# Hand-written drain of the first layer's chunk pipeline on the scalar, vector and tensor engines

A Trainium2 kernel in raw Bass, reviewed for correctness before it was run.

## The reference

~~~python
import numpy as np
import jax
import jax.numpy as jnp
def _softmax(x, axis=-1):
    return jax.nn.softmax(x, axis=axis)
def _gelu(x):
    return jax.nn.gelu(x, approximate=True)
def _silu(x):
    return jax.nn.silu(x)
def _sigmoid(x):
    return jax.nn.sigmoid(x)
def _layernorm(x, axis=-1, eps=1e-05):
    m = jnp.mean(x, axis=axis, keepdims=True)
    v = jnp.var(x, axis=axis, keepdims=True)
    return (x - m) / jnp.sqrt(v + eps)
def _scatter_add(tgt, idx, src, axis=0):
    return tgt.at[idx].add(src)
def _segment_sum(src, seg, n):
    return jax.ops.segment_sum(src, seg, n)
kernel_name = 'mk_adj_ffn_d1_adj_r2_c44228'
def setup_inputs(seed: int=0):
    np.random.seed(seed)
    _w = jnp.asarray
    def _rec_inputs():
        import jax
        import jax.numpy as jnp
        _gk = jax.random.key(seed)
        x = -0.0001546 + 1 * jax.random.normal(jax.random.fold_in(_gk, 1), (128, 128, 128), jnp.float32)
        _a = jax.random.bernoulli(jax.random.fold_in(_gk, 2), 0.125, (128, 128))
        _a = jnp.logical_or(_a, jnp.swapaxes(_a, -1, -2))
        _a = jnp.logical_or(_a, jnp.eye(128, dtype=bool))
        _af = _a.astype(jnp.float32)
        _af = _af * jax.random.uniform(jax.random.fold_in(_gk, 3), (128, 128), jnp.float32, 0.05, 0.999927)
        adj = _af
        return (x, adj)
    x, adj = _rec_inputs()
    def _L0_gnn_setup():
        import jax, jax.numpy as jnp
        import numpy as np
        B, N, D = (2048, 128, 128)
        key = jax.random.key(seed)
        ks = jax.random.split(key, 6)
        return {'label': jax.random.normal(ks[0], (B, N, D), dtype=jnp.float32), 'adj_in': jax.random.uniform(ks[1], (N, N), dtype=jnp.float32), 'adj_out': jax.random.uniform(ks[2], (N, N), dtype=jnp.float32), 'edge_bias': jnp.zeros((N, D), dtype=jnp.float32), 'gate_weight': jax.random.normal(ks[3], (D, 1), dtype=jnp.float32) * (6.0 / (D + 1)) ** 0.5, 'bias_gate': jnp.zeros((N, 1), dtype=jnp.float32), 'out_edge_bias': jnp.zeros((N, D), dtype=jnp.float32), 'out_gate_weight': jax.random.normal(ks[4], (D, 1), dtype=jnp.float32) * (6.0 / (D + 1)) ** 0.5, 'out_bias_gate': jnp.zeros((N, 1), dtype=jnp.float32), 'loop_gate': jax.random.normal(ks[5], (D, 1), dtype=jnp.float32) * (6.0 / (D + 1)) ** 0.5}
    _L0_gnn_all = _L0_gnn_setup()
    _L0_gnn_in = {k: v for k, v in _L0_gnn_all.items() if k in ('edge_bias', 'gate_weight', 'bias_gate', 'out_edge_bias', 'out_gate_weight', 'out_bias_gate', 'loop_gate')}
    del _L0_gnn_all
    def _L0_ffn_setup():
        import jax, jax.numpy as jnp
        import numpy as np
        TOP_K = 2
        key = jax.random.key(seed)
        ks = jax.random.split(key, 4)
        B, L, D, H, E = (8, 2048, 128, 512, 8)
        s = 0.02
        return {'x': jax.random.normal(ks[0], (B, L, D), jnp.float32), 'Wg': jax.random.normal(ks[1], (D, E), jnp.float32) * s, 'bg': jnp.zeros((E,), jnp.float32), 'W1': jax.random.normal(ks[2], (E, D, H), jnp.float32) * s, 'b1': jnp.zeros((E, H), jnp.float32), 'W2': jax.random.normal(ks[3], (E, H, D), jnp.float32) * s, 'b2': jnp.zeros((E, D), jnp.float32)}
    _L0_ffn_all = _L0_ffn_setup()
    _L0_ffn_in = {k: v for k, v in _L0_ffn_all.items() if k in ('Wg', 'bg', 'W1', 'b1', 'W2', 'b2')}
    del _L0_ffn_all
    return {'x': x, 'adj': adj, 'L0_gnn_edge_bias': _L0_gnn_in['edge_bias'], 'L0_gnn_gate_weight': _L0_gnn_in['gate_weight'], 'L0_gnn_bias_gate': _L0_gnn_in['bias_gate'], 'L0_gnn_out_edge_bias': _L0_gnn_in['out_edge_bias'], 'L0_gnn_out_gate_weight': _L0_gnn_in['out_gate_weight'], 'L0_gnn_out_bias_gate': _L0_gnn_in['out_bias_gate'], 'L0_gnn_loop_gate': _L0_gnn_in['loop_gate'], 'L0_ffn_Wg': _L0_ffn_in['Wg'], 'L0_ffn_bg': _L0_ffn_in['bg'], 'L0_ffn_W1': _L0_ffn_in['W1'], 'L0_ffn_b1': _L0_ffn_in['b1'], 'L0_ffn_W2': _L0_ffn_in['W2'], 'L0_ffn_b2': _L0_ffn_in['b2']}
def reference(x, adj, L0_gnn_edge_bias, L0_gnn_gate_weight, L0_gnn_bias_gate, L0_gnn_out_edge_bias, L0_gnn_out_gate_weight, L0_gnn_out_bias_gate, L0_gnn_loop_gate, L0_ffn_Wg, L0_ffn_bg, L0_ffn_W1, L0_ffn_b1, L0_ffn_W2, L0_ffn_b2):
    import jax
    import jax.numpy as jnp
    def _L0_gnn_ref(label, adj_in, adj_out, edge_bias, gate_weight, bias_gate, out_edge_bias, out_gate_weight, out_bias_gate, loop_gate):
        import jax, jax.numpy as jnp
        import numpy as np
        B, N, D = (2048, 128, 128)
        h = label
        origin = jax.lax.stop_gradient(jnp.where(adj_in <= 0, adj_in, 1.0))
        h_in = jnp.einsum('mn,bnd->bmd', origin * adj_in, h)
        in_gate = jnp.einsum('bnd,do->bno', h, gate_weight) + bias_gate
        msg_in = (h_in + edge_bias) * jax.nn.sigmoid(in_gate)
        h_out = jnp.einsum('mn,bnd->bmd', origin.T * adj_out, h)
        out_gate = jnp.einsum('bnd,do->bno', h, out_gate_weight) + out_bias_gate
        msg_out = (h_out + out_edge_bias) * jax.nn.sigmoid(out_gate)
        lp_gate = jnp.einsum('bnd,do->bno', h, loop_gate)
        msg_loop = h * jax.nn.sigmoid(lp_gate)
        return jax.nn.relu(msg_in + msg_out + msg_loop)
    def _L0_ffn_ref(x, Wg, bg, W1, b1, W2, b2):
        import jax, jax.numpy as jnp
        import numpy as np
        TOP_K = 2
        B, L, D = x.shape
        E = W1.shape[0]
        xf = x.reshape(-1, D)
        gate_logits = xf @ Wg + bg
        top_w, top_i = jax.lax.top_k(gate_logits, TOP_K)
        top_w = jax.nn.softmax(top_w, axis=-1)
        w_dense = jnp.sum(jax.nn.one_hot(top_i, E, dtype=xf.dtype) * top_w[..., None], axis=1)
        out = jnp.zeros_like(xf)
        for e in range(E):
            h = jax.nn.gelu(xf @ W1[e] + b1[e], approximate=False)
            out = out + w_dense[:, e:e + 1] * (h @ W2[e] + b2[e])
        return out.reshape(B, L, D)
    x = x + _L0_gnn_ref(_layernorm(x, axis=-1), adj, adj, L0_gnn_edge_bias, L0_gnn_gate_weight, L0_gnn_bias_gate, L0_gnn_out_edge_bias, L0_gnn_out_gate_weight, L0_gnn_out_bias_gate, L0_gnn_loop_gate)
    x = x + _L0_ffn_ref(_layernorm(x, axis=-1), L0_ffn_Wg, L0_ffn_bg, L0_ffn_W1, L0_ffn_b1, L0_ffn_W2, L0_ffn_b2)
    return x
_drawn_inputs = setup_inputs
def setup_inputs(seed=0):
    import zlib
    import numpy as np
    out = dict(_drawn_inputs(seed))
    spreads = {'L0_gnn_edge_bias': (0.0, 0.555),
     'L0_gnn_bias_gate': (0.0, 0.628),
     'L0_gnn_out_edge_bias': (0.0, 0.557),
     'L0_gnn_out_bias_gate': (0.0, 0.628),
     'L0_ffn_bg': (0.0, 0.554),
     'L0_ffn_b1': (0.0, 0.8),
     'L0_ffn_b2': (0.0, 0.351)}
    factors = {'L0_ffn_W1': 4.59, 'L0_ffn_W2': 4.187}
    for name, (base, spread) in spreads.items():
        noise = np.random.default_rng([zlib.crc32(name.encode()), seed]).standard_normal(out[name].shape)
        drawn = base * np.exp(spread * noise) if base else spread * noise
        out[name] = jnp.asarray(drawn.astype(out[name].dtype))
    for name, factor in factors.items():
        out[name] = (out[name] * factor).astype(out[name].dtype)
    return out
~~~

## The kernel before

This version passed the check below.

Parts that the change does not touch are left out, as marked.

~~~python
from contextlib import ExitStack
import concourse.bass as bass
from concourse import mybir
F32 = mybir.dt.float32
F32R = mybir.dt.float32r
BF16 = mybir.dt.bfloat16
I32 = mybir.dt.int32
U32 = mybir.dt.uint32
ALU = mybir.AluOpType
ACT = mybir.ActivationFunctionType
AX_X = mybir.AxisListType.X
P = 128
G = 8
E = 8
EPS = 1e-5
RSQRT_SEED = float(0x5F3759DF)
TILE = 256
BLK = TILE // P
ROW = 2 * P + 4
W_AT, NEXT_AT, TOKEN_AT = 2 * P, 2 * P + 2, 2 * P + 3
PASSES = 2
NREG = PASSES * E
BIG = float(1 << 23)
class Turn:
# ... lines 25 to 35 left out
    def real(self):
        return not isinstance(self.index, int) or 0 <= self.index < self.total
def wait_turn(eng, sem, each, turn, more):
    value = turn.group * (each * turn.unroll) + (each * turn.step + more)
    if not isinstance(value, int) or value > 0:
        eng.wait_ge(sem, value)
def wait_slot(eng, sems, each, turn, more):
    ring = len(sems)
    s = turn.slot(ring)
    wait_turn(eng, sems[s], each, Turn(turn.group, (turn.step - s) // ring, turn.unroll // ring, 0), more)
class Own:
    def __init__(self, eng, sem):
        self.eng, self.sem, self.n = eng, sem, 0
    def __call__(self, ins):
        ins.then_inc(self.sem, 1)
        self.n += 1
        return self.n
    def sync(self, until=None):
        until = self.n if until is None else until
        if until > 0:
            self.eng.wait_ge(self.sem, until)
def program(nc, x, x_turned, adj, edges, gate_weights, gate_biases, Wg, bg, W1, W2, biases, out):
    N, NB, D = x.shape
    H = W1.shape[2]
    assert N == P and D == P and NB % (4 * G) == 0 and W1.shape[1] == E
    FC = H // P
    CHUNKS = NB // G
    TOKENS = NB * N
    NU = TOKENS // TILE + E - 2
    UNITS = PASSES * NU
    HIGH = (E - 2) * TOKENS
    NROWS = 2 * (E - 1) * TOKENS + 2 * TILE
    UA, UT = 4, 16
    WR, BR, GR, AHEAD = 2, 8, 16, 4
    EARLY = [2 * AHEAD, 3 * AHEAD]
    IN, BACK = 3, 2
    LATE = 1
    PART = CHUNKS - 4
    RING = 5
    assert CHUNKS % UA == 0 and E == 8 and NU <= P and 16 * NROWS < 1 << 24
    LAG = 6
    TURNS = CHUNKS + LAG
    CUT = NU // UT
    LOAD_SPANS = [(1, CUT), (CUT + 1, UNITS // UT)]
    BLANK = NROWS - 2 * TILE
    def unit_at(k):
        return Turn(k // UT, k % UT, UT, UNITS)
    ALL = 48 * (UNITS // 48 + 1)
    def unit(k):
        return Turn(0, k, ALL, UNITS)
    def bank_of_outputs(k):
        return 5 + 2 * (k + BACK) % 3
    def bank_of_rows(k):
        return 5 + (2 * (k - IN) + 1) % 3
    w_dram = nc.dram_tensor("w_split", (E, 2, P, 2 * H), F32).ap()
    rows = nc.dram_tensor("rows", (NROWS, ROW), F32).ap()
    out_rows = out.rearrange("b n d -> (b n) d")
    with ExitStack() as ctx:
        def sb(name, shape, dt=F32):
            return ctx.enter_context(nc.sbuf_tensor(name, list(shape), dt))
        def sem(name):
            return ctx.enter_context(nc.semaphore(name))
        bank = ctx.enter_context(nc.psum_tensor("bank", [P, 8, 512], F32))
        ident = sb("ident", [P, P])
        ident_r = sb("ident_r", [P, P], F32R)
        before = sb("before", [P, P], BF16)
        ones_b = sb("ones_b", [P, P], BF16)
        region = sb("region", [P, NREG, G], BF16)
        iota_i = sb("iota_i", [P, E], I32)
        iota_f = sb("iota_f", [P, E])
        node_i = sb("node_i", [P, 1], I32)
        node_f = sb("node_f", [P, 3])
        node_least = sb("node_least", [P, 3])
        token_of = sb("token_of", [P, NB], I32)
        slot_i = sb("slot_i", [P, BLK], I32)
        slot_f = sb("slot_f", [P, BLK])
        start_f = sb("start_f", [P, PASSES])
        keep = sb("keep", [P, NREG, G + 1])
        keep_c = sb("keep_c", [P, PASSES, E])
        adj_s = sb("adj_s", [P, P])
        adj_t = sb("adj_t", [P, P])
        tmp_m = sb("tmp_m", [P, 2, P])
        adj_in = sb("adj_in", [P, P])
        adj_out = sb("adj_out", [P, P])
        eb = sb("eb", [P, 2, P])
        eb_hi = sb("eb_hi", [P, 2, 4, P], F32R)
        eb_lo = sb("eb_lo", [P, 2, 4, P], F32R)
        gate_w = sb("gate_w", [P, 3])
        gate_wc = sb("gate_wc", [P, 3])
        mean_m = sb("mean_m", [P, P])
        gate_b = sb("gate_b", [P, 2])
        wg_s = sb("wg_s", [P, E])
        bg_s = sb("bg_s", [P, E])
        xs = sb("xs", [P, 4, G, D])
        hs = sb("hs", [P, 2, G, D])
        row = sb("row", [P, RING, G, ROW])
        row_i = row[:].bitcast(I32)
        x_t = sb("x_t", [P, 2, G, P])
        h2T = sb("h2T", [P, G, P])
        t_in = sb("t_in", [P, G, D])
        t_sum = sb("t_sum", [P, G, D])
# ... lines 137 to 294 left out
        N_CONST = 19
        block = ctx.enter_context(nc.Block())
        @block.sync
        def _(sp):
            def load_x(t):
                if t.real:
                    wait_turn(sp, s_x1, 1, t.back(4), 1)
                    b = t.index * G
                    sp.dma_start(xs[:, t.slot(4)], x[:, bass.ds(b, G), :]).then_inc(s_x[t.slot(4)], 16)
                    wait_turn(sp, s_gate, 1, t, -1)
                    sp.dma_start(x_t[:, t.slot(2)], x_turned[:, bass.ds(b, G), :]).then_inc(s_xt_in[t.slot(2)], 16)
# ... lines 306 to 317 left out
            def chunk_of(k):
                return Turn(k // UA, k % UA, UA, CHUNKS)
            def clear(first, until):
                for c in range(first, until):
                    sp.dma_start(rows[c * TOKENS:c * TOKENS + TILE].rearrange("(p j) k -> p j k", j=BLK),
                                 zero.unsqueeze(1).to_broadcast([P, BLK, ROW])).then_inc(s_blank, 16)
            load_x(chunk_of(0))
            sp.dma_start(adj_s[:], adj).then_inc(s_adjin, 16)
# ... lines 326 to 360 left out
            MOST = 16 * BLANK + 2 * E - 1
# ... lines 362 to 392 left out
            def biases_in(t, code_):
                if t.real:
# ... lines 395 to 397 left out
                    sp.dma_start(b_t[:, k], biases[bass.ds(new, 1)].rearrange("a p k -> (a p) k")).then_inc(s_bt[k], 16)
            def step(t, now, then, rows_too=True):
                if then is not None:
                    layer_in(t.on(1), then, 0)
                    biases_in(t.on(1), then)
                layer_in(t, now, 1)
                if rows_too:
                    rows_in(t.on(AHEAD), now)
            def first_pass(until):
                early = entries(PASSES, 0, AHEAD, MOST)
                least = entries(2 * PASSES + 1, 0, EARLY[0], CHUNKS - PART + 1, 1)
                for i in range(4):
                    sp.wait_ge(s_row[i], 16 * G * PART // 4)
                def ready(k):
                    if k == AHEAD:
# ... lines 413 to 420 left out
                for k in range(until):
# ... lines 422 to 424 left out
                    elif k + AHEAD == EARLY[0]:
                        sp.wait_ge(s_land, CHUNKS - PART + 1)
                    rows_in(unit_at(k + AHEAD), now[k])
            def between_passes(first, until):
                now = codes(first, NU - first)
                early = entries(PASSES + 1, 0, AHEAD, MOST)
# ... lines 431 to 442 left out
            def group(g, k):
                now = entries(k, g * UT - k * NU, UT + 1, MOST)
                for i in range(UT):
                    step(Turn(g, i, UT, UNITS), now[i], now[i + 1])
            def written_out(first, until):
                now = codes(first, until - first)
                for k in range(first, until):
# ... lines 450 to 461 left out
        def _(pool):
            own = Own(pool, s_pool)
            pool.memset(ident[:], 0.0).then_inc(s_const, 1)
            pool.memset(ones_b[:], 1.0).then_inc(s_const, 1)
            pool.memset(keep[:], 1.0).then_inc(s_const, 1)
            pool.memset(mean_m[:], 1.0 / D).then_inc(s_const, 1)
            pool.memset(zero, 0.0).then_inc(s_const, 1)
# ... lines 469 to 480 left out
            pool.affine_select(out=before[:], in_=ones_b[:], pattern=[[1, P]], compare_op=ALU.is_gt,
                               fill=0.0, base=0, channel_multiplier=-1).then_inc(s_const, 1)
            pool.memset(keep[:, :, 0:1], 0.0).then_inc(s_const, 1)
            pool.memset(keep_c[:, :, 0:1], 0.0).then_inc(s_const, 1)
            for e in range(1, E):
# ... lines 486 to 489 left out
            def scatter_rows(t):
                if t.real:
                    wait_turn(pool, s_slot, 1, t, 1)
                    wait_turn(pool, s_rw, 1, t, 1)
                    r = t.index % RING
                    landing = s_row[t.index % 4] if t.index < PART else s_late[t.index - PART]
# ... lines 496 to 534 left out
        def _(act):
# ... lines 536 to 538 left out
            act.dma_start(wg_s[:], Wg).then_inc(s_small, 16)
            act.dma_start(bg_s[:], bg.partition_broadcast(P)).then_inc(s_small, 16)
            def split_hi(k):
                act.wait_ge(s_wl[k], 16)
# ... lines 543 to 545 left out
            def gates(t):
                if t.real:
                    if isinstance(t.index, int) and t.index == 0:
                        act.wait_ge(s_small, 16 * 5)
                    wait_turn(act, s_gnorm, 1, t, 1)
                    wait_turn(act, s_tout, 2, t, -2)
                    for k in range(3):
                        bias = gate_b[:, k:k + 1] if k < 2 else 0.0
# ... lines 554 to 564 left out
            def loop_terms(t, k):
                if t.real:
                    wait_turn(act, s_tout, 2, t, k - 1)
                    for b in range(4 * k, 4 * k + 4):
                        last = act.activation(t_loop[:, b, :], hs[:, t.slot(2), b, :], ACT.Copy, scale=sig[:, t.slot(2), 2, b:b + 1])
                    last.then_inc(s_loop, 1)
            def norm1(t, turn_):
                if t.real:
                    wait_turn(act, s_norms, 1, turn_, 0)
                    wait_turn(act, s_prod, 2, t, -2)
                    wait_turn(act, s_tout, 2, t, -2)
                    for b in range(G):
                        last = act.activation(hs[:, t.slot(2), b, :], xs[:, t.slot(4), b, :], ACT.Identity,
                                              scale=rstd[:, 0, b:b + 1], bias=shift[:, 0, b:b + 1])
                        if b % 4 == 3:
                            last.then_inc(s_h, 1)
            def norm2(t, turn_):
                if t.real:
                    wait_turn(act, s_norms, 1, turn_, 0)
                    for b in range(G):
                        last = act.activation(row[:, t.index % RING, b, 0:P], row[:, t.index % RING, b, P:2 * P], ACT.Identity,
                                              scale=rstd[:, 1, b:b + 1], bias=shift[:, 1, b:b + 1])
                        if b % 4 == 3:
                            last.then_inc(s_h2, 1)
            def copy_t(t, s_from, s_done_, dst, s_free):
                if t.real:
                    wait_turn(act, s_free, 1, t, 0)
                    for k in range(2):
                        wait_turn(act, s_from, 2, t, k + 1)
                        act.activation(dst[:, 4 * k:4 * k + 4, :], ps_t[:, k], ACT.Copy).then_inc(s_done_, 1)
            def row_weights(t):
                if t.real:
                    wait_turn(act, s_margin, 1, t, 1)
                    act.activation(row[:, t.index % RING, :, W_AT], margin[:], ACT.Sigmoid)
                    act.activation(row[:, t.index % RING, :, W_AT + 1], margin[:], ACT.Sigmoid, scale=-1.0).then_inc(s_rw, 1)
            def turn(t):
                norm1(t.back(1), t)
                gates(t.back(1))
                times_in(t.back(2), [1])
                loop_terms(t.back(2), 0)
                norm2(t.back(4), t)
                loop_terms(t.back(2), 1)
                times_in(t.back(1), [0])
                copy_t(t.back(4), s_h2t_ps, s_h2t, h2T, s_logit)
                row_weights(t.back(5))
                if isinstance(t.index, int) and 1 <= t.index <= 4:
                    for k in range(2 * t.index - 2, 2 * t.index):
                        split_hi(k)
            act.wait_ge(s_const, N_CONST)
            act.activation(warm[:], start_f[:], ACT.Sigmoid)
            act.activation(ident_r[:], ident[:], ACT.Copy).then_inc(s_adj, 1)
            for k in range(TURNS):
                turn(Turn(k // UA, k % UA, UA, CHUNKS))
            act.activation(warm[:], start_f[:], ACT.Gelu)
            def tile_hi(t):
                wait_turn(act, s_xt, 1, t, 1)
                act.activation(in_hi[:, t.slot(IN)], ps_x(t), ACT.Copy).then_inc(s_inhi, 1)
            def gelu(t):
                s, w = t.slot(2), t.slot(BR)
                wait_turn(act, s_hlo, 1, t, -1)
                wait_slot(act, s_bt, 16, t, 16)
                for half in range(2):
                    wait_turn(act, s_mm1, 2, t, half + 1)
                    for i in range(2):
                        c = 2 * half + i
                        last = act.activation(act_f[:, s, c, :], ps_h(t, half)[:, i, :], ACT.Gelu, bias=b_t[:, w, c:c + 1])
                    last.then_inc(s_act, 1)
            def copy_y(t):
                w = t.slot(BR)
                wait_turn(act, s_mm2, 1, t, 1)
                wait_turn(act, s_o, 1, t, 1 - BACK)
                act.activation(y_t[:, t.slot(BACK), :], ps_y(t), ACT.Identity, bias=b_t[:, w, FC:FC + 1]).then_inc(s_y, 1)
            units = range(UNITS)
            for k in units[:IN]:
                tile_hi(unit(k))
            for k in units:
                if k - LATE - 1 in units:
                    copy_y(unit(k - LATE - 1))
                gelu(unit(k))
                if k + IN in units:
                    tile_hi(unit(k + IN))
            for k in units[-LATE - 1:]:
                copy_y(unit(k))
        @block.vector
        def _(dve):
            own = Own(dve, s_dve)
            dve.wait_ge(s_const, N_CONST)
            dve.tensor_copy(iota_f[:], iota_i[:]).then_inc(s_iota, 1)
            dve.tensor_copy(node_f[:, 0:1], node_i[:]).then_inc(s_iota, 1)
            dve.tensor_scalar(node_f[:, 1:2], node_i[:], float(AHEAD), None, ALU.add).then_inc(s_iota, 1)
            dve.tensor_scalar(node_f[:, 2:3], node_i[:], -float(WR), None, ALU.add).then_inc(s_iota, 1)
            dve.memset(node_least[:, 0:2], 0.0).then_inc(s_iota, 1)
            dve.tensor_scalar(node_least[:, 2:3], node_i[:], -float(WR), 0.0, ALU.add, ALU.min).then_inc(s_iota, 1)
            dve.tensor_copy(slot_f[:], slot_i[:]).then_inc(s_iota, 1)
            def matrices():
# ... lines 660 to 673 left out
                for k in range(2):
                    src = eb[:, k, :].unsqueeze(1).to_broadcast([P, 4, P])
                    own(dve.tensor_copy(eb_hi[:, k], src))
                    own.sync()
                    dve.tensor_tensor(eb_lo[:, k], src, eb_hi[:, k].bitcast(F32), ALU.subtract).then_inc(s_adj, 1)
            def centre():
                dve.wait_ge(s_mean, 1)
                dve.tensor_tensor(gate_wc[:], gate_w[:], ps_mean, ALU.subtract).then_inc(s_centred, 1)
            def place_ranks(t):
                if t.real:
                    wait_turn(dve, s_rank, 1, t, 1)
                    dve.tensor_tensor(ranked[:], ps_rank, hot[:, :, 1:G + 1], ALU.mult).then_inc(s_rread, 1)
            def place_rows(t):
                if t.real:
                    dve.tensor_copy(row_i[:, t.index % RING, :, TOKEN_AT], token_of[:, bass.ds(t.index * G, G)])
                    by_pass = ranked[:].rearrange("p (k e) g -> p k g e", e=E)
                    wait_turn(dve, s_rread, 1, t, 1)
                    with nc.allow_low_precision(reason="whole numbers, one of them not zero"):
                        dve.tensor_reduce(slot_low[:, t.index % RING, :], by_pass[:, 0], AX_X, ALU.add)
                        dve.tensor_reduce(row_i[:, t.index % RING, :, NEXT_AT], by_pass[:, 1], AX_X, ALU.add).then_inc(s_slot, 1)
            def turn(t, before_):
                one, mid, two, rt_, pl = t, t.back(2), t.back(3), t.back(5), t.back(LAG)
                norms = one.real or two.real
                own.sync(before_)
                if t.index < CHUNKS + 4:
                    wait_turn(dve, s_norms, 1, t, 0)
                def sums(kind, src, b):
                    return dve.bn_stats(stats[:, kind, b:b + 2, :].rearrange("p g k -> p (g k)"),
# ... lines 702 to 706 left out
                if two.real:
# ... lines 708 to 710 left out
                    if left >= 0:
                        dve.wait_ge(s_row[left % 4], 16 * G * (left // 4 + 1))
                    wait_turn(dve, s_tout, 2, two, 2)
                    dve.scalar_tensor_tensor(out=row[:, two.index % RING, :, P:2 * P], in0=t_sum[:], scalar=0.0,
                                             in1=xs[:, two.slot(4)], op0=ALU.max, op1=ALU.add).then_inc(s_x1, 1)
                summed = 0
                if one.real:
# ... lines 718 to 722 left out
                if two.real:
                    wait_turn(dve, s_x1, 1, two, 1)
                    for b in range(0, G, 2):
                        last = sums(1, row[:, two.index % RING, :, P:2 * P], b)
                    summed = own(last)
                place_rows(pl)
                def times_out(b):
                    if mid.real:
# ... lines 731 to 733 left out
                        if two.real and b == 0:
                            wait_turn(dve, s_x1, 1, two, 1)
                        ins = dve.scalar_tensor_tensor(out=t_sum[:, b, :], in0=ps_out[:, b // 4, b % 4, :],
                                                       scalar=sig[:, mid.slot(2), 1, b:b + 1], in1=t_in[:, b, :],
# ... lines 738 to 740 left out
                def add_loop(k):
                    if mid.real:
                        wait_turn(dve, s_oread, 2, mid, 1 + k)
                        wait_turn(dve, s_loop, 2, mid, 1 + k)
                        half = slice(4 * k, 4 * k + 4)
                        dve.tensor_tensor(t_sum[:, half, :], t_sum[:, half, :], t_loop[:, half, :], ALU.add).then_inc(s_tout, 1)
                def find(b):
                    if rt_.real:
# ... lines 749 to 760 left out
                if rt_.real:
                    wait_turn(dve, s_logit, 1, rt_, 1)
                    dve.tensor_tensor(logit[:], ps_logit, bg_s[:].unsqueeze(1).to_broadcast([P, G, E]), ALU.add).then_inc(s_lsum, 1)
                if norms:
                    own.sync(at)
                    at = own(dve.tensor_scalar(ln_bits[:, 0], var.bitcast(I32), 1, None, ALU.logical_shift_right))
                if rt_.real:
                    wait_turn(dve, s_lsum, 1, rt_, 1)
                    for b in range(G):
                        last = dve.max(top[:, b, :], logit[:, b, :])
# ... lines 771 to 803 left out
                if rt_.real:
                    own.sync(paired)
                    signed = own(dve.tensor_scalar(sign, order, 2.0, -1.0, ALU.mult, ALU.add))
                    wait_turn(dve, s_rread, 1, rt_, 0)
                    dve.tensor_copy(hot[:, :, 0:1], count[:, :, G:G + 1])
                if norms:
                    own.sync(at)
                    at = own(dve.tensor_tensor(a, y, y, ALU.mult))
                if rt_.real:
                    hotted = own(dve.tensor_tensor(hot[:, :, 1:G + 1].rearrange("p (k e) g -> p k e g", e=E),
                                                   iota_f[:].unsqueeze(1).unsqueeze(3).to_broadcast([P, PASSES, E, G]),
                                                   pair[:].unsqueeze(2).to_broadcast([P, PASSES, E, G]), ALU.is_equal))
                times_out(4)
                if norms:
                    own.sync(at)
                    at = own(dve.scalar_tensor_tensor(out=c, in0=a, scalar=-0.5 * 0.375 ** 3, in1=var, op0=ALU.mult, op1=ALU.mult))
                if rt_.real:
                    wait_turn(dve, s_rw, 1, rt_, 0)
                    own.sync(signed)
                    dve.tensor_tensor(margin[:], diff, sign, ALU.mult).then_inc(s_margin, 1)
                times_out(5)
                if norms:
                    own.sync(at)
                    if one.real:
                        wait_turn(dve, s_h, 2, one, 0)
                    else:
                        dve.wait_ge(s_h, 2 * CHUNKS)
                    wait_turn(dve, s_h2, 2, two, 0)
                    at = own(dve.scalar_tensor_tensor(out=rstd[:], in0=c, scalar=1.5 * 0.375, in1=y, op0=ALU.add, op1=ALU.mult))
                if rt_.real:
                    if rt_.index == PART:
                        dve.tensor_copy(part[:], count[:, :, G]).then_inc(s_part, 1)
                        dve.wait_ge(s_part, 1)
                    own.sync(hotted)
                    dve.tensor_tensor_scan(count[:].rearrange("p c g -> p (c g)"), keep[:].rearrange("p c g -> p (c g)"),
                                           hot[:].rearrange("p c g -> p (c g)"), 0.0, ALU.mult, ALU.add).then_inc(s_hot, 1)
                times_out(6)
                if norms:
                    own.sync(at)
                    dve.scalar_tensor_tensor(out=shift[:], in0=mean, scalar=-1.0, in1=rstd[:],
                                             op0=ALU.mult, op1=ALU.mult).then_inc(s_norms, 1)
                times_out(7)
                if t.index == 0:
                    centre()
                    matrices()
                if one.real:
                    wait_turn(dve, s_gate, 1, one, 1)
                    wait_turn(dve, s_sig, 1, one, 0)
                    dve.tensor_tensor(gate[:], ps_gate[:, :, 0:3].rearrange("p g k -> p k g"),
                                      rstd[:, 0].unsqueeze(1).to_broadcast([P, 3, G]), ALU.mult).then_inc(s_gnorm, 1)
                until = own.n
                add_loop(1)
                return until
            dve.wait_ge(s_adjt, 1)
            dve.tensor_copy(adj_t[:], ps_t[:, 0, 0, :]).then_inc(s_adjc, 1)
            own(dve.memset(count[:], 0.0))
            own(dve.memset(stats[:], 1.0))
            own.sync()
            until = own.n
            for k in range(TURNS - 1):
                until = turn(Turn(k // UA, k % UA, UA, CHUNKS), until)
            own.sync()
            dve.wait_ge(s_tot, 1)
            dve.wait_ge(s_iota, 7)
            tiles, cnt, upto, base, dcnt = (cls[:, i] for i in range(5))
            own(dve.tensor_scalar(cls_i[:, 0], ps_tot, TILE - 1.0, None, ALU.add))
            own(dve.tensor_copy(cnt, ps_tot))
            own(dve.tensor_copy(part_of[:, 0], ps_part[:, 0]))
            own(dve.tensor_scalar(row_of[:, :, 0], node_f[:], float(TILE), None, ALU.mult))
            own.sync()
            own(dve.tensor_scalar(cls_i[:, 1], cls_i[:, 0], TILE.bit_length() - 1, None, ALU.logical_shift_right))
            own(dve.tensor_copy(dcnt[:, :, 0:1], cnt[:, :, 0:1]))
            own(dve.tensor_tensor(dcnt[:, :, 1:E], cnt[:, :, 1:E], cnt[:, :, 0:E - 1], ALU.subtract))
            own.sync()
            own(dve.tensor_copy(tiles, cls_i[:, 1]))
            own(dve.tensor_copy(part_of[:, 1, 0:1], part_of[:, 0, 0:1]))
            own(dve.tensor_tensor(part_of[:, 1, 1:E], part_of[:, 0, 1:E], part_of[:, 0, 0:E - 1], ALU.subtract))
            own.sync()
            own(dve.tensor_tensor_scan(upto.rearrange("p k e -> p (k e)"), keep_c[:].rearrange("p k e -> p (k e)"),
                                       tiles.rearrange("p k e -> p (k e)"), 0.0, ALU.mult, ALU.add))
            own.sync()
            own(dve.tensor_tensor(base, upto, tiles, ALU.subtract))
            own.sync()
            own(dve.tensor_scalar(last_unit[:], upto[:, :, E - 1], -1.0, None, ALU.add))
            own(dve.tensor_scalar(blank_units[:], upto[:, 1, E - 1:E], -1.0, float(NU), ALU.mult, ALU.add))
            own(dve.tensor_scalar(base_row[:], base, float(TILE), None, ALU.mult))
            own.sync()
            own(dve.tensor_scalar(node_to[:, :, 0], node_f[:], last_unit[:, 0:1], None, ALU.min))
            own(dve.tensor_scalar(row_of[:, :, 1], node_f[:], blank_units[:], float(TILE), ALU.subtract, ALU.mult))
            own(dve.tensor_scalar(node_to[:, :, 1], node_f[:], blank_units[:], last_unit[:, 1:2], ALU.subtract, ALU.min))
            own.sync()
            own(dve.tensor_tensor(node_to[:, :, 1], node_to[:, :, 1], node_least[:], ALU.max))
            own(dve.tensor_scalar(blank_seg[:], row_of[:, 0:2, 1], 0.0, BIG, ALU.is_lt, ALU.mult))
            own(dve.tensor_scalar(blank_row[:], row_of[:, 0:2, 1], 0.0, float(BLANK) + 7 / 16, ALU.is_lt, ALU.mult))
            own(dve.tensor_scalar(is_unit[:], row_of[:, 0, 1:2], 0.0, None, ALU.is_ge))
            own.sync()
            for i in range(3):
                own(dve.tensor_tensor(begun[:, i], base, node_to[:, i].unsqueeze(2).to_broadcast([P, PASSES, E]), ALU.is_le))
            own.sync()
            own(dve.tensor_reduce(expert[:], begun[:], AX_X, ALU.add))
# ... lines 904 to 909 left out
            first, rows_of, seg, lim, at, start = (unit_at_[:, i] for i in range(6))
            own(dve.scalar_tensor_tensor(out=change[:], in0=expert[:, 2], scalar=1.0, in1=expert[:, 0], op0=ALU.max, op1=ALU.not_equal))
            own(dve.tensor_reduce(first, at_unit[:, 0], AX_X, ALU.max))
            own(dve.tensor_reduce(rows_of, at_unit[:, 1], AX_X, ALU.add))
# ... lines 914 to 933 left out
            dve.scalar_tensor_tensor(out=code[:, 0:PASSES], in0=start[:, 1], scalar=16.0, in1=new[:], op0=ALU.mult, op1=ALU.add).then_inc(s_code, 1)
            dve.tensor_scalar(code[:, PASSES:2 * PASSES], start[:, 0], 16.0, None, ALU.mult).then_inc(s_code, 1)
            dve.tensor_scalar(code[:, 2 * PASSES:2 * PASSES + 1], need[:], is_unit[:], 1.0, ALU.mult, ALU.add).then_inc(s_code, 1)
            dve.tensor_scalar(code[:, 2 * PASSES + 1:2 * PASSES + 2], of_unit[:, 1:2], float(CHUNKS - PART), 1.0,
                              ALU.mult, ALU.add).then_inc(s_code, 1)
            for i in range(2):
                dve.tensor_copy(ends_rep[:, i], ends[:, i].unsqueeze(2).to_broadcast([P, PASSES, P])).then_inc(s_ends, 1)
            dve.wait_ge(s_tab_ps, 1)
            dve.tensor_copy(table[:], ps_table).then_inc(s_tab, 1)
# ... lines 943 to 954 left out
            def tile_lo(t):
                wait_turn(dve, s_inhi, 1, t, 1)
                k = t.slot(IN)
                dve.tensor_tensor(in_lo[:, k], ps_x(t), in_hi[:, k].bitcast(F32), ALU.subtract).then_inc(s_inlo, 1)
            def hidden_hi(t):
                wait_turn(dve, s_mm2, 1, t, -LATE)
                wait_turn(dve, s_act, 2, t, 2)
                dve.tensor_copy(act_hi[:, t.slot(LATE + 1)], act_f[:, t.slot(2)]).then_inc(s_hhi, 1)
            def hidden_lo(t):
                s = t.slot(LATE + 1)
                wait_turn(dve, s_hhi, 1, t, 1)
                dve.tensor_tensor(act_lo[:, s], act_f[:, t.slot(2)], act_hi[:, s].bitcast(F32), ALU.subtract).then_inc(s_hlo, 1)
            def sum_up(t):
                g, second = t.slot(GR), int(t.index >= NU)
# ... lines 969 to 990 left out
        def _(pe):
# ... lines 992 to 1014 left out
            def outer(t, k):
                product(t, k, ps_out, adj_out, 1, s_oread, s_prod)
            def ranks(t):
                if t.real:
                    pe.wait_ge(s_gnorm, min(t.index + LAG, CHUNKS))
                    wait_turn(pe, s_slot, 1, t, 0)
                    wait_turn(pe, s_hot, 1, t, 1)
                    pe.matmul(ps_rank, before[:], hot[:, :, 1:G + 1], start=True, stop=False)
                    pe.matmul(ps_rank, ones_b[:], region[:], start=False, stop=False)
                    pe.matmul(ps_rank, ones_b[:], count[:, :, 0:G], start=False, stop=True).then_inc(s_rank, 1)
            def gates(t, k):
                if t.real:
                    if k == 0:
                        if t.index == 0:
                            pe.wait_ge(s_centred, 1)
                        wait_slot(pe, s_xt_in, 16, t, 16)
                        wait_turn(pe, s_gnorm, 1, t, 0)
                        wait_turn(pe, s_rread, 1, t.back(LAG), 1)
                    for b in range(4 * k, 4 * k + 4):
                        last = pe.matmul(ps_gate[:, b, 0:3], x_t[:, t.slot(2), b, :], gate_wc[:], start=True, stop=True)
                    if k == 1:
                        last.then_inc(s_gate, 1)
            def logits(t, k):
                if t.real:
                    wait_turn(pe, s_h2t, 2, t, 1 + k)
                    wait_turn(pe, s_lsum, 1, t, 0)
                    for b in range(4 * k, 4 * k + 4):
                        last = pe.matmul(ps_logit[:, b, :], h2T[:, b, :], wg_s[:], start=True, stop=True)
                    if k == 1:
                        last.then_inc(s_logit, 1)
            def turn(t):
                inner(t.back(2), 1)
                ranks(t.back(LAG))
                logits(t.back(5), 0)
                outer(t.back(2), 1)
                logits(t.back(5), 1)
                inner(t.back(1), 0)
                gates(t, 0)
                outer(t.back(1), 0)
                gates(t, 1)
                two = t.back(4)
                if two.real:
                    transposed(two, lambda b: row[:, two.index % RING, b, 0:P], s_h2, s_h2t_ps, (s_h2t, 2, two), -1)
            pe.wait_ge(s_small, 16 * 5)
            pe.matmul(ps_mean, mean_m[:], gate_w[:], start=True, stop=True).then_inc(s_mean, 1)
            for k in range(TURNS):
                turn(Turn(k // UA, k % UA, UA, CHUNKS))
            pe.wait_ge(s_lsum, CHUNKS)
            pe.matmul(ps_tot.rearrange("p k e -> p (k e)"), ones_b[:], count[:, :, G], start=True, stop=True)
            pe.wait_ge(s_part, 1)
            pe.matmul(ps_part.rearrange("p k e -> p (k e)"), ones_b[:], part[:], start=True, stop=True).then_inc(s_tot, 1)
            pe.wait_ge(s_code, 4)
            pe.wait_ge(s_tout, 2 * CHUNKS)
            pe.transpose(ps_table, code[:], ident[:]).then_inc(s_tab_ps, 1)
            pe.wait_ge(s_ends, 2)
            for i in range(2):
                for k in range(PASSES):
                    last = pe.matmul(ps_ends[:, i, k], ends_rep[:, i, k], ident[:], start=True, stop=True)
            last.then_inc(s_ends_ps, 1)
            def unit_turned(t):
                g = t.slot(GR)
                wait_slot(pe, s_got, 16, t, 16)
                wait_turn(pe, s_done, 1, t, -IN - BACK)
                for j in range(BLK):
                    last = pe.transpose(ps_x(t)[:, j * P:(j + 1) * P], got[:, g, j, 0:P], ident[:])
                last.then_inc(s_xt, 1)
            def layer1(t):
                s, w = t.slot(IN), t.slot(WR)
                wait_slot(pe, s_w1, 16, t, 16)
                wait_turn(pe, s_inlo, 1, t, 1)
                for half in range(2):
                    wait_turn(pe, s_act, 2, t, half - 2)
                    for i in range(2):
                        c = 2 * half + i
                        hi, lo = (w1_t[:, w, k, c * P:(c + 1) * P] for k in range(2))
                        dst = ps_h(t, half)[:, i, :]
                        pe.matmul(dst, hi, in_hi[:, s], start=True, stop=False)
                        pe.matmul(dst, hi, in_lo[:, s], start=False, stop=False)
                        last = pe.matmul(dst, lo, in_hi[:, s], start=False, stop=True)
                    last.then_inc(s_mm1, 1)
            def layer2(t):
                s, w = t.slot(LATE + 1), t.slot(WR)
                wait_slot(pe, s_w2, 16, t, 16)
                wait_turn(pe, s_hhi, 1, t, 1)
                wait_turn(pe, s_y, 1, t, -1)
                for c in range(FC):
# ... lines 1101 to 1108 left out
            def unit_back(t):
# ... lines 1110 to 1116 left out
                last.then_inc(s_o, 1)
            pe.wait_ge(s_slot, CHUNKS)
            units = range(UNITS)
            for k in units[:IN]:
# ... lines 1121 to 1135 left out
def laid_out(x, adj, L0_gnn_edge_bias, L0_gnn_gate_weight, L0_gnn_bias_gate, L0_gnn_out_edge_bias, L0_gnn_out_gate_weight,
# ... lines 1137 to 1139 left out
    E_, D, H = W1.shape
# ... lines 1141 to 1154 left out
def kernel(**inputs):
# ... lines 1156 to 1161 left out
    for name, a in laid_out(**inputs).items():
        a = _np.ascontiguousarray(a)
        arrays[f"in_{name}_dram"] = a
        args.append(nc.dram_tensor(f"in_{name}_dram", a.shape, _mybir.dt.from_np(a.dtype), kind="ExternalInput").ap())
    shape = inputs["x"].shape
    args.append(nc.dram_tensor("out_0_dram", shape, _mybir.dt.float32, kind="ExternalOutput").ap())
# ... lines 1168 to 1171 left out
~~~

## The change

The chunk pipeline used to run its full turn body for every trailing turn, although most stages had nothing left to do there. The change stops the shared loop after `CHUNKS + 2` turns on ACT, DVE and PE, and writes the remaining work out explicitly: the second norm and the transposes of the last one or two chunks, and the logits, top-two routing, ranks and row weights of the last three or four chunks. The steps are ordered so that each engine starts its next piece as early as its inputs allow, which shortens the tail before the expert phase. A small `chunk(k)` helper replaces the repeated `Turn(...)` expression.

~~~diff
--- before.py
+++ after.py
@@ -82,8 +82,10 @@
         return Turn(k // UT, k % UT, UT, UNITS)
     ALL = 48 * (UNITS // 48 + 1)
     def unit(k):
         return Turn(0, k, ALL, UNITS)
+    def chunk(k):
+        return Turn(k // UA, k % UA, UA, CHUNKS)
     def bank_of_outputs(k):
         return 5 + 2 * (k + BACK) % 3
     def bank_of_rows(k):
         return 5 + (2 * (k - IN) + 1) % 3
@@ -612,10 +614,17 @@
                         split_hi(k)
             act.wait_ge(s_const, N_CONST)
             act.activation(warm[:], start_f[:], ACT.Sigmoid)
             act.activation(ident_r[:], ident[:], ACT.Copy).then_inc(s_adj, 1)
-            for k in range(TURNS):
-                turn(Turn(k // UA, k % UA, UA, CHUNKS))
+            for k in range(CHUNKS + 2):
+                turn(chunk(k))
+            norm2(chunk(CHUNKS - 2), chunk(CHUNKS + 2))
+            copy_t(chunk(CHUNKS - 2), s_h2t_ps, s_h2t, h2T, s_logit)
+            norm2(chunk(CHUNKS - 1), chunk(CHUNKS + 3))
+            row_weights(chunk(CHUNKS - 3))
+            copy_t(chunk(CHUNKS - 1), s_h2t_ps, s_h2t, h2T, s_logit)
+            row_weights(chunk(CHUNKS - 2))
+            row_weights(chunk(CHUNKS - 1))
             act.activation(warm[:], start_f[:], ACT.Gelu)
             def tile_hi(t):
                 wait_turn(act, s_xt, 1, t, 1)
                 act.activation(in_hi[:, t.slot(IN)], ps_x(t), ACT.Copy).then_inc(s_inhi, 1)
@@ -859,10 +868,86 @@
             own(dve.memset(count[:], 0.0))
             own(dve.memset(stats[:], 1.0))
             own.sync()
             until = own.n
-            for k in range(TURNS - 1):
-                until = turn(Turn(k // UA, k % UA, UA, CHUNKS), until)
+            for k in range(CHUNKS + 2):
+                until = turn(chunk(k), until)
+            def last_sums(t):
+                own.sync(until)
+                dve.wait_ge(s_norms, CHUNKS + 2)
+                left = t.index - RING
+                dve.wait_ge(s_row[left % 4], 16 * G * (left // 4 + 1))
+                wait_turn(dve, s_tout, 2, t, 2)
+                x1 = row[:, t.index % RING, :, P:2 * P]
+                dve.scalar_tensor_tensor(out=x1, in0=t_sum[:], scalar=0.0, in1=xs[:, t.slot(4)], op0=ALU.max, op1=ALU.add).then_inc(s_x1, 1)
+                wait_turn(dve, s_x1, 1, t, 1)
+                for b in range(0, G, 2):
+                    own(dve.bn_stats(stats[:, 1, b:b + 2, :].rearrange("p g k -> p (g k)"), x1[:, b:b + 2].rearrange("p g d -> p d g")))
+            def last_norms(t):
+                var, a, c, w, y = (ln_tmp[:, i, 1] for i in range(5))
+                now = ln_bits[:, 1, 1].bitcast(F32)
+                own.sync()
+                own(dve.tensor_scalar(var, stats[:, 1, :, 2], 1.0 / D, EPS, ALU.mult, ALU.add))
+                own.sync()
+                own(dve.tensor_scalar(ln_bits[:, 0, 1], var.bitcast(I32), 1, None, ALU.logical_shift_right))
+                own.sync()
+                own(dve.tensor_scalar(ln_bits[:, 1, 1], ln_bits[:, 0, 1], -1.0, RSQRT_SEED, ALU.mult, ALU.add))
+                own.sync()
+                own(dve.tensor_tensor(a, now, now, ALU.mult))
+                own.sync()
+                own(dve.tensor_tensor(w, a, var, ALU.mult))
+                own.sync()
+                own(dve.scalar_tensor_tensor(out=c, in0=w, scalar=-10.0 / 3.0, in1=w, op0=ALU.add, op1=ALU.mult))
+                own.sync()
+                own(dve.scalar_tensor_tensor(out=y, in0=c, scalar=5.0, in1=now, op0=ALU.add, op1=ALU.mult))
+                own.sync()
+                own(dve.tensor_tensor(a, y, y, ALU.mult))
+                own.sync()
+                own(dve.scalar_tensor_tensor(out=c, in0=a, scalar=-0.5 * 0.375 ** 3, in1=var, op0=ALU.mult, op1=ALU.mult))
+                own.sync()
+                wait_turn(dve, s_h2, 2, t, 0)
+                own(dve.scalar_tensor_tensor(out=rstd[:, 1], in0=c, scalar=1.5 * 0.375, in1=y, op0=ALU.add, op1=ALU.mult))
+                own.sync()
+                dve.scalar_tensor_tensor(out=shift[:, 1], in0=stats[:, 1, :, 1], scalar=-1.0, in1=rstd[:, 1],
+                                         op0=ALU.mult, op1=ALU.mult).then_inc(s_norms, 1)
+            def last_two(t):
+                wait_turn(dve, s_logit, 1, t, 1)
+                dve.tensor_tensor(logit[:], ps_logit, bg_s[:].unsqueeze(1).to_broadcast([P, G, E]), ALU.add).then_inc(s_lsum, 1)
+                wait_turn(dve, s_lsum, 1, t, 1)
+                for b in range(G):
+                    own(dve.max(top[:, b, :], logit[:, b, :]))
+                own.sync()
+                dve.tensor_tensor(rt[:, 2, :], top[:, :, 0], top[:, :, 1], ALU.subtract)
+                for b in range(G):
+                    own(dve.max_index(top_at[:, b, :], top[:, b, :], logit[:, b, :]))
+                own.sync()
+                i0, i1 = top_at[:, :, 0], top_at[:, :, 1]
+                own(dve.tensor_tensor(pair[:, 0, :], i0, i1, ALU.min))
+                own(dve.tensor_tensor(pair[:, 1, :], i0, i1, ALU.max))
+                own(dve.tensor_tensor(rt[:, 0, :], i0, i1, ALU.is_lt))
+                own.sync()
+                own(dve.tensor_scalar(rt[:, 1, :], rt[:, 0, :], 2.0, -1.0, ALU.mult, ALU.add))
+            def last_counts(t):
+                wait_turn(dve, s_rread, 1, t, 0)
+                dve.tensor_copy(hot[:, :, 0:1], count[:, :, G:G + 1])
+                own(dve.tensor_tensor(hot[:, :, 1:G + 1].rearrange("p (k e) g -> p k e g", e=E),
+                                      iota_f[:].unsqueeze(1).unsqueeze(3).to_broadcast([P, PASSES, E, G]),
+                                      pair[:].unsqueeze(2).to_broadcast([P, PASSES, E, G]), ALU.is_equal))
+                wait_turn(dve, s_rw, 1, t, 0)
+                dve.tensor_tensor(margin[:], rt[:, 2, :], rt[:, 1, :], ALU.mult).then_inc(s_margin, 1)
+                own.sync()
+                dve.tensor_tensor_scan(count[:].rearrange("p c g -> p (c g)"), keep[:].rearrange("p c g -> p (c g)"),
+                                       hot[:].rearrange("p c g -> p (c g)"), 0.0, ALU.mult, ALU.add).then_inc(s_hot, 1)
+            last_sums(chunk(CHUNKS - 1))
+            last_norms(chunk(CHUNKS - 1))
+            place_ranks(chunk(CHUNKS - 4))
+            place_rows(chunk(CHUNKS - 4))
+            for k in range(CHUNKS - 3, CHUNKS):
+                last_two(chunk(k))
+                if k > CHUNKS - 3:
+                    place_ranks(chunk(k - 1))
+                    place_rows(chunk(k - 1))
+                last_counts(chunk(k))
             own.sync()
             dve.wait_ge(s_tot, 1)
             dve.wait_ge(s_iota, 7)
             tiles, cnt, upto, base, dcnt = (cls[:, i] for i in range(5))
@@ -1056,10 +1141,24 @@
                 if two.real:
                     transposed(two, lambda b: row[:, two.index % RING, b, 0:P], s_h2, s_h2t_ps, (s_h2t, 2, two), -1)
             pe.wait_ge(s_small, 16 * 5)
             pe.matmul(ps_mean, mean_m[:], gate_w[:], start=True, stop=True).then_inc(s_mean, 1)
-            for k in range(TURNS):
-                turn(Turn(k // UA, k % UA, UA, CHUNKS))
+            for k in range(CHUNKS + 2):
+                turn(chunk(k))
+            def turned_rows(t):
+                transposed(t, lambda b: row[:, t.index % RING, b, 0:P], s_h2, s_h2t_ps, (s_h2t, 2, t), -1)
+            for k in range(2):
+                logits(chunk(CHUNKS - 3), k)
+            ranks(chunk(CHUNKS - 4))
+            turned_rows(chunk(CHUNKS - 2))
+            for k in range(2):
+                logits(chunk(CHUNKS - 2), k)
+            turned_rows(chunk(CHUNKS - 1))
+            ranks(chunk(CHUNKS - 3))
+            for k in range(2):
+                logits(chunk(CHUNKS - 1), k)
+            ranks(chunk(CHUNKS - 2))
+            ranks(chunk(CHUNKS - 1))
             pe.wait_ge(s_lsum, CHUNKS)
             pe.matmul(ps_tot.rearrange("p k e -> p (k e)"), ones_b[:], count[:, :, G], start=True, stop=True)
             pe.wait_ge(s_part, 1)
             pe.matmul(ps_part.rearrange("p k e -> p (k e)"), ones_b[:], part[:], start=True, stop=True).then_inc(s_tot, 1)
~~~

## The check

The check is the build for the chip, then a run in the instruction-level simulator with its race detector on. The run must end, and the outputs must be finite and agree with the reference within bounds. The ways it can end:

A. it passes
B. a data race: two accesses to the same memory (SBUF, PSUM or DRAM) that nothing orders, a PSUM bank conflict among them
C. a semaphore race: a wait that different increments can meet, or an increment or clear that is not ordered with a wait and can change what the wait sees
D. deadlock or hang: instructions wait on each other for ever, whether the build finds the cycle, the simulator stops, or the run times out
E. NaN or inf turns up in an output or on the way
F. wrong values: finite, but they differ from the reference by more than the check allows
G. a read of memory that was never written or still holds another tile's data, or an access out of bounds
H. the build refuses the kernel: no space, an operand or instruction that the hardware rules do not allow, or a check of the builder such as low-precision accumulation
I. the chip stops the program with an error

## The review, before the run

Numbers: NB=128, G=8, so CHUNKS=16, LAG=6, TURNS=22, PART=12, RING=5. The loops now end after turn 17.

**Coverage.**
- ACT at turn 17 has finished norm1, gates, times_in and loop_terms for all chunks, norm2 and copy_t to 13, and row_weights to 12. The tail adds norm2 and copy_t 14–15 and row_weights 13–15.
- PE has finished logits to 12, ranks to 11 and transposes to 13. The tail adds the rest once each.
- DVE has `two` to 14, `rt_` to 12 and `pl` to 11. The tail adds sums and norms for 15, routing 13–15 and placement 12–14. The old loop, `range(TURNS - 1)`, also stopped placement at 14. The `PART` snapshot belongs to rt_=12, which is still in the loop.

**Counts and deadlock.**
- `s_norms` is 18 after turn 17 and `last_norms` makes it 19. norm2(14) waits for 18 and norm2(15) for 19.
- `last_norms` waits for `s_h2` ≥ 30, which norm2(14) gives without needing anything later from DVE.
- PE logits(13) needs `s_lsum` 13 and ranks(12) needs `s_slot` 12 and `s_hot` 13. All come from turn 17.
- logits(14) needs last_two(13). ranks(13) needs last_counts(13) and place_rows(12). copy_t(15) needs logits(14) and the transpose of 15. row_weights(13) needs margin 13. No cycle appears.

**Buffers across engines.**
- Row slot 0 for chunk 15 waits for chunk 10: `s_row[2]` ≥ 384, which is three chunks of 128.
- `rstd[:, 1]` and `shift[:, 1]` are rewritten after norm2(14).
- `h2T` is guarded by `s_logit`, `ps_logit` by `s_lsum`, `ps_rank` by `s_slot`, `hot` and `count` by `s_rread`, and `margin` by `s_rw`. The reordered PE steps keep these guards, so no new PSUM bank conflict is visible.

**Numerics.** `last_norms` is the same seed, third-order step and Newton step, and the 0.375 factors work out. It syncs after every step. The sign and margin algebra matches the sigmoid pair.

**Dependencies inside DVE.** The old code waits for nearly every value that DVE wrote itself. Even the copy to `part` is followed by `dve.wait_ge(s_part, 1)` before the scan overwrites `count`. The Trainium skill's page on VectorE says the drain between instructions does not make a same-engine read-after-write safe, so program order alone should not satisfy the detector.

Most of the tail obeys this. `logit` is followed by a wait on `s_lsum`, and `top`, `top_at` and `pair` are followed by `own.sync()`. The unsignalled `rt[:, 2, :]` is covered by the later `max_index` increments. Reuse of `rt` in the next chunk is covered by the `s_lsum` wait.

The least trustworthy place is the seam between `last_two` and `last_counts`. `last_two` ends with `own(dve.tensor_scalar(rt[:, 1, :], rt[:, 0, :], 2.0, -1.0, ...))` and no sync. `last_counts` then reads it in `dve.tensor_tensor(margin[:], rt[:, 2, :], rt[:, 1, :], ALU.mult)`, and its `own.sync()` comes only afterwards. The old turn had `own.sync(signed)` directly before this multiply.

- For k=14 and 15, `place_ranks` and `place_rows` sit between. `place_rows` waits for `s_rread`, raised by a DVE instruction issued after the sign, so the sign is ordered.
- For k=13 the guard `if k > CHUNKS - 3` skips them. What remains is `s_rread` ≥ 13, raised by place_ranks(12) before last_two(13), and `s_rw` ≥ 13, raised by row_weights(12) on ACT from the previous margin. Neither follows the sign write.

Chunk 13's sign is therefore written and read on DVE with no semaphore between. Two other DVE instructions lie between, which may hide it on silicon but gives no ordering edge. An in-order simulator would still compute right values, so the race report should come first.

Chances: A 13%, B 78%, C 1%, D 3%, E 1%, F 2%, G 1%, H 1%, I 0%.

Forecast: B

## The result

The version failed with a data race.

~~~text
RaceCondition: Single-core race (core 0)
READ(rt) without proper synchronization with prior op WRITE(rt) which is DVE instruction #965, but this READ is only synchronized with DVE instructions through #964.
Prior Instruction I-10277 : DVE TensorScalarPtr wait:S[dve_own]>=306 out=[dt.float32@rt_set+8:[[24, 128], [1, 8]]] in=[dt.float32@rt_set:[[24, 128], [1, 8]], 2, -1] op0=AluOpType.mult reverse0=False op1=AluOpType.add reverse1=False apply_transpose=False is_tensor_scalar_addr=False is_scalar_tensor_tensor=False is_tensor_tensor_scan=False negate_second_output=False  update:S[dve_own]++1
Current Instruction I-10282 : DVE TensorTensor wait:S[row_weights_ready]>=13 out=[dt.float32@margin_set:[[8, 128], [1, 8]]] in=[dt.float32@rt_set+16:[[24, 128], [1, 8]], dt.float32@rt_set+8:[[24, 128], [1, 8]]] op=AluOpType.mult  update:S[margins_ready]++1
~~~

## The repair

A later version passed the same check. Against the failing version:

~~~diff
--- before.py
+++ after.py
@@ -921,24 +921,26 @@
                     own(dve.max_index(top_at[:, b, :], top[:, b, :], logit[:, b, :]))
                 own.sync()
                 i0, i1 = top_at[:, :, 0], top_at[:, :, 1]
                 own(dve.tensor_tensor(pair[:, 0, :], i0, i1, ALU.min))
                 own(dve.tensor_tensor(pair[:, 1, :], i0, i1, ALU.max))
                 own(dve.tensor_tensor(rt[:, 0, :], i0, i1, ALU.is_lt))
                 own.sync()
                 own(dve.tensor_scalar(rt[:, 1, :], rt[:, 0, :], 2.0, -1.0, ALU.mult, ALU.add))
             def last_counts(t):
+                signed = own.n
                 wait_turn(dve, s_rread, 1, t, 0)
                 dve.tensor_copy(hot[:, :, 0:1], count[:, :, G:G + 1])
                 own(dve.tensor_tensor(hot[:, :, 1:G + 1].rearrange("p (k e) g -> p k e g", e=E),
                                       iota_f[:].unsqueeze(1).unsqueeze(3).to_broadcast([P, PASSES, E, G]),
                                       pair[:].unsqueeze(2).to_broadcast([P, PASSES, E, G]), ALU.is_equal))
                 wait_turn(dve, s_rw, 1, t, 0)
+                own.sync(signed)
                 dve.tensor_tensor(margin[:], rt[:, 2, :], rt[:, 1, :], ALU.mult).then_inc(s_margin, 1)
                 own.sync()
                 dve.tensor_tensor_scan(count[:].rearrange("p c g -> p (c g)"), keep[:].rearrange("p c g -> p (c g)"),
                                        hot[:].rearrange("p c g -> p (c g)"), 0.0, ALU.mult, ALU.add).then_inc(s_hot, 1)
             last_sums(chunk(CHUNKS - 1))
             last_norms(chunk(CHUNKS - 1))
             place_ranks(chunk(CHUNKS - 4))
             place_rows(chunk(CHUNKS - 4))
             for k in range(CHUNKS - 3, CHUNKS):
~~~

## Which parts matter

Each of these was run through the same check:

- only the part of the repair at lines 930 to 930 (from `wait_turn(dve, s_rread, 1, t, 0)`) of the failing version: failed with a data race, as before

## Why

**The fault.** `last_two` ends by writing the sign of each pair into `rt[:, 1, :]`:

`own(dve.tensor_scalar(rt[:, 1, :], rt[:, 0, :], 2.0, -1.0, ALU.mult, ALU.add))`

`own` attaches an increment of `s_dve` and counts it; it does not wait. `last_counts` then reads the sign in

`dve.tensor_tensor(margin[:], rt[:, 2, :], rt[:, 1, :], ALU.mult)`

Its own `own.sync()` comes one line after that read. The turn body that this tail replaces had `own.sync(signed)` directly before the same multiply. The rewrite split the work into two functions and lost that wait at the seam.

**Matching the message.** The prior instruction writes `rt_set+8` with a row of 24, which is `rt[:, 1, :]` in a tile of three rows of eight. It uses constants 2 and -1 with mult and add, so it is the sign. The current instruction reads `rt_set+16` and `rt_set+8` and writes `margin_set`, so it is the margin multiply.

Its wait is `S[row_weights_ready]>=13`. `wait_turn(dve, s_rw, 1, t, 0)` gives a value equal to the chunk index, so this is chunk 13. With CHUNKS = 16 that is the first trip of `for k in range(CHUNKS - 3, CHUNKS)`.

**Why nothing orders the two in that trip.**
- The sign itself waits for `S[dve_own]>=306`, so everything up to the `is_lt` is ordered. The sign raises the count to 307, and no instruction before the multiply waits for 307. This agrees with "only synchronized with DVE instructions through #964" when the write is #965.
- `wait_turn(dve, s_rread, 1, t, 0)` asks for 13. `place_ranks(chunk(CHUNKS - 4))` raised it, before `last_two` began.
- `s_rw` reaches 13 through `row_weights` of chunk 12 on ACT. That follows the margin of chunk 12, which is also older than the sign.
- The copy and the `is_equal` in between write `hot`, and nothing before the multiply waits for either of them to complete; the one wait there is the `s_rw` wait above.

In trips 14 and 15 `place_ranks(chunk(k - 1))` runs after the sign, and `place_rows` waits for the `s_rread` increment it makes. By the code that orders the sign. The tool reported only the trip of chunk 13, so the checker's verdict on the other two without the repair is not shown.

**The repair.** `signed = own.n` at the entry of `last_counts` records the count the sign will reach. No `own(...)` call lies in `place_ranks` or `place_rows`, so the number is right in all three trips. `own.sync(signed)` before the multiply then waits for it.

The run of parts shows that the assignment alone is not enough. With only the line added at 930, `signed = own.n`, the same race remained, because that line issues no instruction. The wait does the work, and the assignment only gives it its number. The wait alone was not run, and as written it needs the name.

This is a cure and not a silencing, because the reader now waits on the producer's own completion increment. No line of the repair is unrelated. Since the repaired version passed, no other fault that this check can see stood in the tail.

A plain `own.sync()` at the same place should also work, at the price of waiting for the `is_equal` too (not run).

## On a chip

Possibly, but probably not in practice: the Trainium skill's page on VectorE says a Vector instruction can read stale what the previous one wrote when no semaphore lies between, and also that one intervening Vector instruction removed this in the measurements. Here the `hot` copy and the `is_equal` lie between, so the sign has probably landed by then. Nothing in the code guarantees it, and no chip run is shown.

## The review in hindsight

The review was right in both letter and place. The deciding step was to compare the new seam with the old turn, which "had `own.sync(signed)` directly before this multiply", and then to ask what every remaining wait actually stood for.

It worked this out trip by trip. The guard `if k > CHUNKS - 3` removes `place_ranks` and `place_rows` from the first trip only, which leaves `s_rread` ≥ 13 and `s_rw` ≥ 13, neither of which follows from the sign write. The tool's `S[row_weights_ready]>=13` is that same number.

It also kept `rt[:, 2, :]` apart as covered by the later `max_index` increments, and the message names only the `+8` write. Its counts for `s_norms`, `s_h2` and the PE steps are consistent with the repaired version passing. The claim that the values would still be right in the simulator was not tested, because the race report came first.

## What to carry to other kernels

When a long body is split into helper functions, list each wait of the old body with the read it protects, and find the same wait before the same read in the new code. A wait placed one line after the read does not protect that read. For a value that one engine both writes and reads, program order is not enough: find a wait on the writer's own increment or an explicit drain. If the wait is on a later instruction's increment instead, check that this instruction's completion implies the writer's; a NOP's or a DMA's increment does not by itself show that. Check the first trip of a loop separately when an `if` skips steps there, since the skipped steps may have supplied the only ordering.
